# A change to a kernel

A Trainium2 kernel in raw Bass. Each change is traced through the code before it is run; then its result is given, and at the end why.

## The inputs

From the reference program:

~~~python
kernel_name = 'mk_xattn_ffn_d1_seqx_r4_d99a1c'
~~~

The reference program's inputs, by name, type and shape:

~~~text
x: float32 [2, 1024, 256]
ctx_1024: float32 [2, 154, 256]
mask_BxSxS2_bk0: bool [2, 1024, 154]
L0_xattn_Wq: float32 [256, 256]
L0_xattn_Wkv: float32 [256, 512]
L0_xattn_Wproj: float32 [256, 256]
L0_xattn_bproj: float32 [256]
L0_ffn_router_w: float32 [8, 256]
L0_ffn_w1: float32 [8, 256, 1024]
L0_ffn_b1: float32 [8, 1024]
L0_ffn_w2: float32 [8, 1024, 256]
L0_ffn_b2: float32 [8, 256]
~~~

## The kernel

This version passes the check below. Parts that the changes do not touch are left out, as marked.

~~~python
from contextlib import ExitStack
import concourse.bass as bass
from concourse import mybir
F32 = mybir.dt.float32
F32R = mybir.dt.float32r
BF16 = mybir.dt.bfloat16
I32 = mybir.dt.int32
U8 = mybir.dt.uint8
ALU = mybir.AluOpType
ACT = mybir.ActivationFunctionType
AX_X = mybir.AxisListType.X
P = 128
NEG = -1.0e30
EPS = 1e-5
# ... lines 15 to 19 left out
TT = 4
AU = 5
UN = 10
SLOTS = 2 * UN + 1
# ... lines 24 to 47 left out
MASK_AT = (21, 22)
MAX_AT = (18, 19, 19)
PLACE_AT = (63, 69, 79)
# ... lines 51 to 56 stand in the diff
    events = []
    def at(slot, rank, step, c, i):
        events.append((slot, rank, len(events), (step, c, i)))
    for c in range(4):
        t0 = SLOTS * c
        for i in range(2 * UN):
# ... lines 63 to 67 left out
        if c < 3:
# ... lines 69 to 71 left out
            for n in range(3):
                at(t0 + LAST_DIVIDE_AT[c][n], 2, "divide", c, (1, n, None))
            for t in range(TT):
                at(t0 + FOLD_AT[c][t], 3, "fold", c, t)
            at(t0 + FOLD_AT[c][-1], 3, "std", c, None)
            for i in range(3):
                at(t0 + ROUTE_AT[c] + i, 4, "pick", c, i)
            at(PLACE_AT[c], 7, "place", c, 0)
            at(SLOT_AT[c], 8, "slot", c, 0)
        if c == 0:
            at(KEYS_AT, 9, "keys", 1, 0)
            at(SPREAD_AT, 10, "spread", 1, 0)
            at(TURN_W_AT[0], 17, "turn_w", 0, 0)
            at(TURN_W_AT[1], 17, "turn_w", 0, 1)
            at(FUSE_AT, 18, "fuse", 0, 0)
            at(SIDE_AT[0], 19, "side", 1, 0)
            at(SIDE_TURN_AT[0], 20, "side_turn", 1, 0)
        if c < 2:
            at(t0 + STATS_AT[c], 11, "stats", c + 2, 0)
            at(t0 + NORM_AT[c], 12, "norm", c + 2, 0)
            at(t0 + TURN_AT[c], 14, "turn", c + 2, 0)
            at(t0 + PROJ_AT[c], 15, "proj", c + 2, 0)
# ... lines 94 to 99 stand in the diff
    return [step for slot, _, _, step in schedule() if min(slot // SLOTS, 3) == c]
def scan_steps():
    steps = []
    between = {1: [("norm", 1, 0)], 3: [("low", 0, 0)], 7: [("small", 0, 0)], 8: [("side", 0, 0)], 9: [("mask", 0, 0)], 10: [("side_turn", 0, 0)],
               11: [("turn", 1, 0)], 19: [("vals", 0, 0), ("mask", 1, 0)]}
    for n in range(TT * AU):
        steps.append(("scan", 0, n))
        steps += between.get(n, [])
    return steps + [("max", 0, 0)]
def tail_steps(c):
    steps = []
    for i in range(1 + TT):
        if i < TT:
# ... lines 113 to 119 stand in the diff
    def up(self, instruction):
        instruction.then_inc(self.semaphore, 1)
        self.n += 1
    def settle(self):
        self.engine.wait_ge(self.semaphore, self.n)
def small_jobs():
    jobs = []
# ... lines 127 to 153 left out
def turn_jobs(c):
    return [(("xT", c, k), "act") for k in range(2)]
def step_jobs(steps):
# ... lines 157 to 163 stand in the diff
            jobs += key_jobs(c)
        if step == "vals":
            jobs += [(("v", c), "act"), (("vr", c), "act")]
        if step == "proj":
            jobs += proj_jobs(c)
# ... lines 169 to 174 left out
        if step in ("fuse", "side"):
# ... lines 176 to 181 left out
def build(nc, x, ctx, mask, wq, wkv, wproj, bproj, router, w1, b1, w2, b2, out):
    B, N, D = x.shape
    M = ctx.shape[1]
    H = HEADS
    DH = D // H
    E, _, F = w1.shape
    KC = D // P
    HH = H // KC
    G = H // 2
    CH = 512
    NCH = B * N // CH
    PER_B = N // CH
    T = B * N // P
# ... lines 195 to 197 left out
    CAP = max(-(-3 * B * N // (2 * E)), 1)
    JT = CAP // P
    J = E * JT
    TURNS = ((0, 1), (2,))
    FC = F // P
    ROW = D + 4
    NTOK = B * N
    SCALE = float(DH) ** -0.5
    assert TT == CH // P and JT == 3 and D == 256 and NCH == 4 and 0 < MR < RP and CAP % P == 0 and E % 2 == 0 and H * DH == D
# ... lines 207 to 212 stand in the diff
    mask_t = mask.rearrange("b (t p) m -> p (b t) m", p=P)
    out_rows = out.rearrange("b n d -> (b n) d")
    out_t = out.rearrange("b (t p) d -> p (b t) d", p=P)
    rows = nc.dram_tensor("rows", [NTOK, ROW], F32, kind="Internal").ap()
    rows_t = rows.rearrange("(t p) d -> p t d", p=P)
    k_dram = nc.dram_tensor("k_dram", [B, 2, D, MP], F32, kind="Internal").ap()
    jobs = small_jobs()
    job_at = {name: n for n, (name, _) in enumerate(jobs)}
    with ExitStack() as stack:
# ... lines 222 to 226 left out
        def sem(name):
            return stack.enter_context(nc.semaphore(name))
        bank = [stack.enter_context(nc.psum_tensor(f"bank{i}", [P, 512], F32)) for i in range(8)]
        a_bank, st_bank, o_bank, small_bank = bank[0:2], bank[2:4], bank[4:6], bank[6:8]
        t_bank, y_bank, h_bank = bank[0:2], bank[2:4], bank[4:8]
        ident = sb("ident", [P, P])
        xr = sb("xr", [P, T, ROW])
# ... lines 234 to 243 left out
        w1_sb = [sb("w1_sb0", [P, KC, F])]
        w2_sb = [sb("w2_sb0", [P, FC, D])]
        attention = ExitStack()
        sa = make(attention)
# ... lines 248 to 253 left out
        onesb = sa("onesb", [P, P], BF16)
        trib = sa("trib", [P, P], BF16)
        wq_sb = sa("wq_sb", [P, KC, D])
        wkv_sb = sa("wkv_sb", [P, KC, 2 * D])
        wp_sb = sa("wp_sb", [P, KC, D + E])
# ... lines 259 to 264 left out
        sides = sa("sides", [P, T, E])
# ... lines 266 to 270 left out
        headsel = sa("headsel", [P, HH])
        pairsel = sa("pairsel", [P, 2, P])
        zero = sa("zero", [P, 1])
# ... lines 274 to 283 stand in the diff
        k_lo = sa("k_lo", [P, KC, MP], F32R)
        v_main = [sa(f"v_main{b}", [P, H, RP]) for b in range(B)]
        v_rest = [sa(f"v_rest{b}", [P, H // 4, 4, RP]) for b in range(B)]
        mask_sb = sa("mask_sb", [P, T, M], U8)
        negm = sa("negm", [P, T, P + 4 * RP], BF16)
        maskT = [sa(f"maskT{i}", [P, 2, CH], BF16) for i in range(2)]
        stats = sa("stats", [P, TT, 6])
        stats1 = sa("stats1", [P, TT, 6])
# ... lines 292 to 304 left out
        rz = sa("rz", [P, 2, CH // RP])
        attt = sa("attt", [P, CH // RP, RP])
        att = sa("att", [P, KC, CH])
# ... lines 308 to 314 stand in the diff
        best = sa("best", [P, TT])
        onehot = sa("onehot", [P, T, E], BF16)
# ... lines 317 to 326 stand in the diff
        what = spare[:, T * P:T * (P + 2 * J)].rearrange("p (t c j) -> p t c j", t=T, c=2)
        jsel = spare[:, T * (P + 2 * J):T * (P + 3 * J)].rearrange("p (t j) -> p t j", t=T)
        attention.close()
        w1_hi, w1_lo, w2_hi, w2_lo = [], [], [], []
        for s_ in range(2):
            w1_hi.append(sb(f"w1_hi{s_}", [P, KC, F], F32R))
# ... lines 333 to 349 left out
        l_qs = [sem(f"l_qs{i}") for i in range(2)]
        l_max = [sem(f"l_max{i}") for i in range(2)]
        l_kd = sem("l_kd")
        l_rows, l_out, l_b2 = sem("l_rows"), sem("l_out"), sem("l_b2")
        l_w1 = [sem(f"l_w1_{s}") for s in range(2)]
        l_w2 = [sem(f"l_w2_{s}") for s in range(2)]
        l_first = [sem(f"l_first{j}") for j in range(JT)]
        l_gather = [sem(f"l_gather{s}") for s in range(2)]
        l_store = [sem(f"l_store{j}") for j in range(JT)]
        pool_step, dve_step = sem("pool_step"), sem("dve_step")
        consts_made, mask_made, xn_made, rstd_made, xb_made, keys_zeroed, maxima_zeroed, std_made = (
            sem("consts_made"), sem("mask_made"), sem("xn_made"), sem("rstd_made"), sem("xb_made"), sem("keys_zeroed"),
            sem("maxima_zeroed"), sem("std_made"))
        small_full, small_act, small_dve = sem("small_full"), sem("small_act"), sem("small_dve")
        scan_full, scan_read = sem("scan_full"), sem("scan_read")
# ... lines 365 to 377 stand in the diff
        h_full, h_made, y_made = sem("h_full"), sem("h_made"), sem("y_made")
        y_full = [sem(f"y_full{j}") for j in range(JT)]
        def unit_of(u):
# ... lines 381 to 383 left out
        def act_count(name):
            return sum(who == "act" for _, who in jobs[:job_at[name] + 1])
        def dve_count(name):
            return sum(who == "dve" for _, who in jobs[:job_at[name] + 1])
        def small(name):
            return small_bank[job_at[name] % 2]
# ... lines 390 to 399 left out
        def _(sp):
# ... lines 401 to 416 left out
            def proj(c):
                sp.wait_ge(qhi_made, KC * (c + 1))
                if c >= 2:
                    sp.wait_ge(st_full, 2 * UN * (c - 1))
                for blk in (0, 2, 1):
                    if blk == 1:
                        sp.wait_ge(qlo_made, KC * (c + 1))
# ... lines 424 to 427 left out
            def maxima(c):
                sp.wait_ge(small_act, act_count(("max", c)))
                if c < 2:
                    sp.wait_ge(maxima_zeroed, c + 1)
                if c >= 2:
                    sp.wait_ge(st_full, 2 * UN * (c - 1))
# ... lines 434 to 442 stand in the diff
            def load_w2(e, s):
                sp.dma_start(w2_sb[s][:, :, :], w2[e].rearrange("(k p) d -> p k d", p=P)).then_inc(l_w2[s], 16)
            load_x(0)
            sp.dma_start(ctx_sb[:, :, 0, :], ctx[:, 0:P, :].rearrange("b p d -> p b d")).then_inc(l_ctx, 16)
            sp.dma_start(ctx_sb[0:MR, :, 1, :], ctx[:, P:M, :].rearrange("b p d -> p b d")).then_inc(l_ctx, 16)
            sp.dma_start(wkv_sb[:, :, :], wkv.rearrange("(k p) d -> p k d", p=P)).then_inc(l_wkv, 16)
            sp.dma_start(r_sb[:, :], router).then_inc(l_router, 16)
            load_x(1)
            sp.dma_start(wq_sb[:, :, :], wq.rearrange("(k p) d -> p k d", p=P)).then_inc(l_wq, 16)
            sp.dma_start(mask_sb[:, :, :], mask_t).then_inc(l_mask, 16)
            sp.dma_start(wp_sb[:, :, 0:D], wproj.rearrange("(k p) d -> p k d", p=P)).then_inc(l_small, 16)
            sp.dma_start(bp_sb[:, :], bproj.rearrange("(a d) -> a d", a=1).to_broadcast([P, D])).then_inc(l_small, 16)
            sp.dma_start(b1_sb[:, :], b1.rearrange("e (f p) -> (e f) p", p=P)).then_inc(l_small, 16)
# ... lines 456 to 492 left out
        def _(pool):
            steps = Count(pool, pool_step)
            p = nc.gpsimd
            def make_consts():
# ... lines 497 to 500 left out
                steps.up(p.affine_select(out=ident[:, :], in_=ident[:, :], compare_op=ALU.not_equal, fill=1.0,
                                         base=0, pattern=[[-1, P]], channel_multiplier=1))
# ... lines 503 to 506 left out
                steps.up(p.affine_select(out=headsel[:, :], in_=headsel[:, :], compare_op=ALU.is_ge, fill=0.0,
                                         base=0, pattern=[[-DH, HH]], channel_multiplier=1))
                steps.settle()
                steps.up(p.affine_select(out=headsel[:, :], in_=headsel[:, :], compare_op=ALU.is_ge, fill=0.0,
                                         base=DH - 1, pattern=[[DH, HH]], channel_multiplier=-1))
# ... lines 512 to 515 left out
                p.memset(spent[:, :], 0.0).then_inc(consts_made, 1)
# ... lines 517 to 519 left out
            def make_more_consts():
# ... lines 521 to 523 left out
                steps.up(p.affine_select(out=trib[:, :], in_=onesb[:, :], compare_op=ALU.is_ge, fill=0.0,
                                         base=-1, pattern=[[1, P]], channel_multiplier=-1))
                steps.up(p.affine_select(out=pairsel[:, :, :], in_=pairsel[:, :, :], compare_op=ALU.is_equal, fill=0.0,
                                         base=-96, pattern=[[-1, 2], [0, P]], channel_multiplier=1))
                steps.settle()
                p.memset(spent[:, :], 0.0).then_inc(consts_made, 1)
# ... lines 530 to 542 stand in the diff
                steps.up(p.memset(xr[:, :, D + 2:ROW], 0.0))
                steps.up(p.memset(b2_row[:, :], 0.0))
                pool.wait_ge(l_b2, 48)
# ... lines 546 to 562 left out
            def make_mask(c):
                sl = slice(c * TT, (c + 1) * TT)
# ... lines 565 to 567 left out
            def make_rest_mask(c):
                sl = slice(c * TT, (c + 1) * TT)
# ... lines 570 to 597 left out
            def center():
# ... lines 599 to 610 left out
                p.tensor_tensor(r_sb[:, :], r_sb[:, :], r_half[:, 0:1].to_broadcast([E, D]), ALU.add).then_inc(centered, 1)
            def selectors(b):
                pool.wait_ge(mask_made, b + 2)
                pool.wait_ge(keys_zeroed, b + 1)
                steps.up(p.tensor_copy(ks_main[b][96:P, :, :, :], pairsel[96:P, :, :].unsqueeze(1).to_broadcast([P - 96, G, 2, P])))
                steps.settle()
                to = ks_rest[b][96:P, :, 0:2 * RP].rearrange("p g (a m) -> p g a m", a=2)
                steps.up(p.tensor_copy(to, pairsel[96:P, :, 0:RP].unsqueeze(1).to_broadcast([P - 96, G, 2, RP])))
                steps.settle()
# ... lines 620 to 627 stand in the diff
                pool.wait_ge(small_dve, dve_count(("side_turn", c)))
                sl = slice(c * TT, (c + 1) * TT)
                p.tensor_tensor(sides[:, sl, :], sides[:, sl, :], cb[:, :].unsqueeze(1).to_broadcast([P, TT, E]), ALU.add).then_inc(side_made, 1)
# ... lines 631 to 647 left out
            for stage, c in STAGES:
# ... lines 649 to 664 left out
                if stage == "mix":
                    run(mix_steps(c))
# ... lines 667 to 673 stand in the diff
                    fs = slice(n * FC // 4, (n + 1) * FC // 4)
                    p.tensor_tensor(w2_lo[e % 2][:, fs, :], w2_sb[e % 2][:, fs, :], w2_hi[e % 2][:, fs, :].bitcast(F32),
                                    ALU.subtract).then_inc(w2lo_made, 1)
            def gather(e):
                if e >= 4 or e == 3:
                    pool.wait_ge(l_gather[e % 2], 16 * JT * ((e - 1) // 2 if e % 2 == 0 else e // 2))
                for j in range(JT * e, JT * (e + 1)):
# ... lines 681 to 687 stand in the diff
                if e + 2 < E:
                    gather(e + 2)
                if e + 1 < E:
                    low2(e + 1)
                for j in range(JT):
                    pool.wait_ge(y_made, JT * e + j + 1)
                    p.indirect_dma_start(out_rows, bass.IndirectOffsetOnAxis(ap=tok_store[:, JT * e + j:JT * e + j + 1], axis=0),
                                         xg[:, JT * e + j, 0:D], None, bounds_check=NTOK - 1, oob_is_err=False).then_inc(l_store[j], 16)
# ... lines 696 to 698 left out
        def _(pe):
            mm, tr = nc.tensor.matmul, nc.tensor.transpose
            def open_small(name):
                n = job_at[name]
                if n >= 2:
                    before = jobs[n - 2][0]
                    if jobs[n - 2][1] == "act":
                        pe.wait_ge(small_act, act_count(before))
                    else:
                        pe.wait_ge(small_dve, dve_count(before))
                return small(name)
# ... lines 710 to 855 left out
            def fuse():
# ... lines 857 to 861 left out
                ins.then_inc(small_full, 1)
            def side_(c):
                pe.wait_ge(small_act, act_count(("rT",)))
                pe.wait_ge(small_act, act_count(("xT", c, KC - 1)))
                ps = open_small(("side", c))
                for k in range(KC):
                    for t in range(TT):
                        ins = mm(ps[RP * t:RP * (t + 1), 0:P], rT[:, k, :], xT[:, k, t * P:(t + 1) * P], start=(k == 0), stop=(k == KC - 1),
                                 skip_group_check=True)
                ins.then_inc(small_full, 1)
            def side_turn(c):
                pe.wait_ge(small_act, act_count(("side", c)))
# ... lines 874 to 885 stand in the diff
                    if step == "scores":
                        scores(c, i)
# ... lines 888 to 899 left out
                    if step == "small":
                        turn_small()
                    if step == "place":
                        place(c)
                    if step == "slot":
                        slot(c)
                    if step == "scan":
                        scan(c, i)
                    if step == "fold":
                        fold(c, i)
                    if step == "turn_w":
                        turn_w(i)
                    if step == "fuse":
# ... lines 913 to 921 left out
            def turn_small():
                pe.wait_ge(l_small, 48)
                pe.wait_ge(centered, 1)
                ps = open_small(("rT",))
                for k in range(KC):
                    ins = tr(ps[:, k * E:(k + 1) * E], r_sb[:, k * P:(k + 1) * P], ident[0:E, 0:E])
                ins.then_inc(small_full, 1)
# ... lines 929 to 940 stand in the diff
                    terms.append((onesb, onehot[:, t0 + t, :].unsqueeze(1).to_broadcast([P, TT - 1 - t, E]), t + 1))
                for n, (w, which, t) in enumerate(terms):
                    ins = mm(ps[:, t * E:width], w[:, :], which, start=(n == 0), stop=(n == len(terms) - 1), skip_group_check=True)
                ins.then_inc(small_full, 1)
            def slot(c):
                if c == 0:
                    pe.wait_ge(scan_read, TT * AU * NCH)
# ... lines 948 to 1046 left out
        def _(act):
            a = nc.scalar
            def full(name):
                act.wait_ge(small_full, job_at[name] + 1)
                return small(name)
# ... lines 1052 to 1100 left out
            def maxima(c):
# ... lines 1102 to 1104 left out
                a.activation(nmT[:, :], ps[0:H, :], ACT.Copy, scale=-1.0).then_inc(small_act, 1)
            def exponentials(c, i):
                n = 2 * UN * c + i
                hf, u = divmod(n, UN)
                act.wait_ge(st_full, n + 1)
                if hf:
                    act.wait_ge(pv_done, 3 * (hf - 1) + pv_batch_of(u) + 1)
                a.activation(pt[:, n % UN, :], st_bank[n % 2][:, :], ACT.Exp, scale=SCALE).then_inc(exp_done, 1)
            def turned_w(n):
                ps = full(("turn_w", n))
                if n == 0:
                    a.activation(wpT[:, :, 0:KC, :], ps[:, :].rearrange("p (k a n) -> p k a n", k=KC, a=KC), ACT.Copy).then_inc(small_act, 1)
                else:
                    a.activation(wpT[:, :, KC, :], ps[:, :].rearrange("p (k a n) -> p k a n", k=KC, a=KC)[:, :, 0, :], ACT.Copy).then_inc(small_act, 1)
            def fused():
# ... lines 1120 to 1133 stand in the diff
                        exponentials(c, i)
                    if step == "turn":
                        turned_x(c)
# ... lines 1137 to 1148 left out
                    if step == "small":
                        ps = full(("rT",))
                        a.activation(rT[:, :, 0:E], ps[:, 0:KC * E].rearrange("p (k e) -> p k e", e=E), ACT.Copy).then_inc(small_act, 1)
                        ps = full(("b1T",))
                        a.activation(b1T[:, :], ps[:, 0:E * FC], ACT.Copy).then_inc(small_act, 1)
                    if step == "turn_w":
                        turned_w(i)
                    if step == "fuse":
# ... lines 1157 to 1162 stand in the diff
                        maxima(c)
            def zero_maxima(i):
                a.activation(qs[i][96:P, :, :], zero[96:P, 0:1].unsqueeze(2).to_broadcast([P - 96, G, CH]), ACT.Copy).then_inc(maxima_zeroed, 1)
            act.wait_ge(consts_made, 1)
            zero_maxima(0)
            for stage, c in STAGES:
# ... lines 1169 to 1178 left out
                if stage == "scan":
                    run(scan_steps())
                    zero_maxima(1)
# ... lines 1182 to 1192 stand in the diff
                    a.activation(warm[:, :], zero[:, 0:1], ACT.Gelu)
            def turned(e, s):
                for part_, js in enumerate(TURNS):
# ... lines 1196 to 1199 left out
                    a.activation(to, src, ACT.Copy).then_inc(gT_made, 1)
# ... lines 1201 to 1225 left out
            def high1(s):
# ... lines 1227 to 1238 left out
        def _(dve):
            steps = Count(dve, dve_step)
            v = nc.vector
            def full(name):
                dve.wait_ge(small_full, job_at[name] + 1)
                return small(name)
# ... lines 1245 to 1309 left out
            def divide(c, half, n, t):
                hf = 2 * c + half
                t0, t1 = (0, TT) if t is None else (t, t + 1)
# ... lines 1313 to 1328 left out
                if n == 2:
                    if half == 0 and c:
                        dve.wait_ge(small_full, job_at[("fold", c - 1, TT - 1)] + 1)
                    v.transpose(att[:, half, toks], attt[:, blks, :].rearrange("p k j -> p (k j)")).then_inc(att_made, t1 - t0)
            def fold(c, t):
                if t == 0:
                    dve.wait_ge(xb_made, c + 1)
                    dve.wait_ge(side_made, c + 1)
                    if c:
                        dve.wait_ge(gate_made, c)
# ... lines 1339 to 1355 stand in the diff
                sl = slice(c * TT, (c + 1) * TT)
                v.tensor_tensor(sides[:, sl, :], ps[:, 0:P].rearrange("p (t j) -> p t j", j=RP)[:, :, 0:E],
                                std1[:, sl].unsqueeze(2).to_broadcast([P, TT, E]), ALU.mult).then_inc(small_dve, 1)
# ... lines 1359 to 1365 stand in the diff
                                    ALU.subtract).then_inc(below_made, 1)
                if i == 1:
                    dve.wait_ge(below_made, c + 1)
                    if c == 0:
                        dve.wait_ge(consts_made, 3)
                    steps.up(v.scalar_tensor_tensor(out=rank[:, :, :], in0=below[:, :, :], scalar=0.0, in1=first[:, :, :],
                                                    op0=ALU.is_ge, op1=ALU.mult))
                    steps.settle()
                    steps.up(v.tensor_reduce(best[:, :], rank[:, :, :], AX_X, ALU.max))
                    steps.settle()
                    v.tensor_tensor(onehot[:, sl, :], rank[:, :, :], best[:, :].unsqueeze(2).to_broadcast([P, TT, E]),
                                    ALU.is_equal).then_inc(onehot_made, 1)
                    if c < NCH - 1:
                        dve.wait_ge(onehot_made, c + 1)
# ... lines 1380 to 1388 stand in the diff
                    steps.settle()
                    v.reciprocal(xr[:, sl, D + 2], lsum[:, :]).then_inc(gate_made, 1)
            def run(list_):
                for step, c, i in list_:
                    if step == "stats":
# ... lines 1394 to 1401 stand in the diff
                        scan(c, i)
                    if step == "max":
                        maxima(c)
                    if step == "divide":
                        divide(c, *i)
# ... lines 1407 to 1410 left out
                    if step == "pick":
                        pick(c, i)
                    if step == "place":
                        place(c)
                    if step == "proj":
# ... lines 1416 to 1451 stand in the diff
                dve.wait_ge(slots_full, 1)
                v.tensor_scalar(tok_load[:, :], a_bank[0][:, 0:J], FAR, float(NTOK - 1), ALU.add, ALU.min).then_inc(tok_made, 1)
                steps.up(v.tensor_scalar(tok_store[:, :], a_bank[0][:, 0:J], FAR, None, ALU.add))
                for m in range(1, JT):
                    steps.up(v.tensor_scalar(past[:, m - 1, :], a_bank[1][0:1, 0:E], float(m * P + 1), None, ALU.is_ge))
# ... lines 1457 to 1462 left out
            def low1(s, n, quarter):
                if quarter == 0:
                    dve.wait_ge(w1hi_made, n)
                fs = slice(quarter * (F // 4), (quarter + 1) * (F // 4))
                v.tensor_tensor(w1_lo[s][:, :, fs], w1_sb[s][:, :, fs], w1_hi[s][:, :, fs].bitcast(F32), ALU.subtract).then_inc(w1lo_made, 1)
            def low2(s, n):
                dve.wait_ge(w2hi_made, n)
                for q in range(4):
                    fs = slice(q * FC // 4, (q + 1) * FC // 4)
# ... lines 1472 to 1488 left out
                    fill()
            def normalise_first(j):
                dve.wait_ge(l_first[j], 16)
# ... lines 1492 to 1506 stand in the diff
                dve.wait_ge(t_full, e * len(TURNS))
                for j in range(JT):
                    r = xg[:, e * JT + j, :]
                    v.tensor_scalar(gn[:, s, j, :], r[:, 0:D], r[:, D:D + 1], r[:, D + 1:D + 2],
                                    ALU.subtract, ALU.mult).then_inc(gn_made, 1)
            def turned_part(e, s, part_):
# ... lines 1513 to 1515 left out
                v.tensor_tensor(to, src, turned_aps(gT_hi, s, part_, js)[0].bitcast(F32), ALU.subtract).then_inc(gTlo_made, 1)
# ... lines 1517 to 1552 left out
def kernel(**inputs):
# ... lines 1554 to 1559 left out
    for name in _INS:
        a = _np.ascontiguousarray(inputs[name])
        arrays[f"in_{name}_dram"] = a
        args.append(nc.dram_tensor(f"in_{name}_dram", a.shape, _mybir.dt.from_np(a.dtype), kind="ExternalInput").ap())
    for i, (shape, dtype) in enumerate(_OUTS):
        dt = _mybir.dt.from_np(_np.dtype(dtype))
        args.append(nc.dram_tensor(f"out_{i}_dram", shape, dt, kind="ExternalOutput").ap())
# ... lines 1567 to 1569 left out
~~~

## The check

Each version is built for the chip and then run in the instruction-level simulator with its race detector on. The run must end, and the outputs must be finite and agree with the reference within bounds. A version can fail by a data race, a semaphore race, a deadlock, NaN or inf, wrong values, a read of memory that it has not written, or a refusal by the build. The simulator fills memory that was never written with NaN and refuses most reads of bytes that still belong to an earlier tile.

## Change 1, to the kernel above

~~~diff
--- before.py
+++ after.py
@@ -51,6 +51,8 @@
 SLOT_AT = (72, 74, 94)
 TURN_W_AT = (0, 0)
 FUSE_AT = 1
+HIGH1_AT = (4, 6, 8, 10)
+LOW1_AT = (11, 13, 15, 17)
 SIDE_AT = (4, 14, 21)
 SIDE_TURN_AT = (6, 16, 22)
 def schedule():
@@ -94,6 +96,9 @@
             at(t0 + MASK_AT[c], 16, "mask", c + 2, 0)
             at(t0 + SIDE_AT[c + 1], 19, "side", c + 2, 0)
             at(t0 + SIDE_TURN_AT[c + 1], 20, "side_turn", c + 2, 0)
+    for q in range(4):
+        at(3 * SLOTS + HIGH1_AT[q], 22, "high1", 3, q)
+        at(3 * SLOTS + LOW1_AT[q], 22, "low1", 3, q)
     assert SLOT_AT[0] < SLOT_AT[1] < SLOT_AT[2] and PLACE_AT[0] < PLACE_AT[1] < PLACE_AT[2]
     return sorted(events)
 def mix_steps(c):
@@ -113,7 +118,7 @@
             steps += [("divide", c, (1, n, i)) for n in range(3)]
         if i:
             steps += [("fold", c, i - 1), ("std", c, i - 1)]
-    return steps + [("pick", c, i) for i in range(3)] + [("place", c, 0), ("slot", c, 0)]
+    return steps + [("pick", c, 0), ("pick", c, 1), ("place", c, 0), ("slot", c, 0)]
 class Count:
     def __init__(self, engine, semaphore):
         self.engine, self.semaphore, self.n = engine, semaphore, 0
@@ -157,7 +162,7 @@
     jobs = []
     for step, c, t in steps:
         if step in ("fold", "place"):
-            jobs.append(((step, c, t), "dve"))
+            jobs.append(((step, c, t), "act" if step == "fold" and c == 3 else "dve"))
         if step == "turn":
             jobs += turn_jobs(c)
         if step == "keys":
@@ -207,6 +212,8 @@
     KS_DMAS = 16 * 3 * 2 * 2
     QS_DMAS = 16 * 3 * 4
     FAR = float(2 * NTOK)
+    WHOLE = float(2 ** 23)
+    assert E * CAP < 2 ** 22
     HB = 4
     B2R = 2 * RP + E
     x_t = x.rearrange("b (t p) d -> p (b t) d", p=P)
@@ -274,10 +281,11 @@
         neghalf = sa("neghalf", [P, TT])
         var2 = sa("var2", [P, TT])
         lane = sa("lane", [P, P])
-        part = sa("part", [P, 1])
-        tilefirst = sa("tilefirst", [P, T, J])
         first = sa("first", [P, TT, E])
-        ebase = sa("ebase", [P, T, E])
+        ebase = sa("ebase", [P, E], BF16)
+        limit = sa("limit", [P, E])
+        lane128 = sa("lane128", [P, J])
+        parts = sa("parts", [P, T, 2, J], BF16)
         ctx_sb = sa("ctx_sb", [P, B, 2, D])
         ctxT = sa("ctxT", [P, KC, MP])
         k_hi = sa("k_hi", [P, KC, MP], F32R)
@@ -308,7 +316,6 @@
         lg = sa("lg", [P, TT, E])
         lmax = sa("lmax", [P, TT])
         below = sa("below", [P, TT, E])
-        scaled = sa("scaled", [P, TT, E])
         lex = sa("lex", [P, TT, E])
         lsum = sa("lsum", [P, TT])
         rank = sa("rank", [P, TT, E])
@@ -317,10 +324,13 @@
         count = sa("count", [P, E])
         before = sa("before", [P, NCH - 1, E], BF16)
         cum = sa("cum", [P, T, E])
-        ebs = sa("ebs", [P, T, E])
+        lims = sa("lims", [P, TT, E])
+        last = sa("last", [P, TT])
+        low7 = sa("low7", [P, TT], I32)
+        row = sa("row", [P, T])
         pos = sa("pos", [P, T])
         jslot = sa("jslot", [P, T])
-        over = sa("over", [P, T, JT])
+        over = sa("over", [P, TT])
         b2_left = ot[0:B2R, 0, 0:D]
         spare = negm[:, :, :].rearrange("p t m -> p (t m)")
         psel = spare[:, 0:T * P].rearrange("p (t m) -> p t m", t=T)
@@ -365,13 +375,12 @@
         st_full, exp_done, pv_done, pv_turned, att_made = sem("st_full"), sem("exp_done"), sem("pv_done"), sem("pv_turned"), sem("att_made")
         qhi_made, qlo_made, khi_made, kdhi_made, klo_made = (
             sem("qhi_made"), sem("qlo_made"), sem("khi_made"), sem("kdhi_made"), sem("klo_made"))
-        values_filled, sel_made, max_made, scaled_made = sem("values_filled"), sem("sel_made"), sem("max_made"), sem("scaled_made")
+        values_filled, sel_made, max_made, tail_read = sem("values_filled"), sem("sel_made"), sem("max_made"), sem("tail_read")
         mask_main_made = sem("mask_main_made")
-        xn_dve, var_made, rstd1_made, var2_made = sem("xn_dve"), sem("var_made"), sem("rstd1_made"), sem("var2_made")
+        xn_dve, var_made, rstd1_made, aggr_made = sem("xn_dve"), sem("var_made"), sem("rstd1_made"), sem("aggr_made")
         centered, dev_made, side_made = sem("centered"), sem("dev_made"), sem("side_made")
         below_made, lex_made, gate_made, onehot_made, before_made, what_made, slots_full, tok_made, more_made = (
             sem("below_made"), sem("lex_made"), sem("gate_made"), sem("onehot_made"), sem("before_made"), sem("what_made"), sem("slots_full"), sem("tok_made"), sem("more_made"))
-        gathers_issued = sem("gathers_issued")
         gn_made, t_full, gT_made = sem("gn_made"), sem("t_full"), sem("gT_made")
         w1hi_made, w1lo_made, w2hi_made, w2lo_made, hlo_made, gTlo_made = (
             sem("w1hi_made"), sem("w1lo_made"), sem("w2hi_made"), sem("w2lo_made"), sem("hlo_made"), sem("gTlo_made"))
@@ -434,9 +443,16 @@
                 for a in range(2):
                     sp.dma_start(qs[c % 2][96 + a:97 + a, :, :].bitcast(F32), nmT[a:H:2, :].bitcast(F32)).then_inc(l_max[c % 2], 16)
             def store_rows(c):
-                sp.wait_ge(gate_made, c + 1)
                 sl = slice(c * TT, (c + 1) * TT)
-                sp.dma_start(rows_t[:, sl, :], xr[:, sl, :]).then_inc(l_rows, 16)
+                if c < NCH - 1:
+                    sp.wait_ge(gate_made, c + 1)
+                    sp.dma_start(rows_t[:, sl, :], xr[:, sl, :]).then_inc(l_rows, 16)
+                else:
+                    for t in range(TT):
+                        sp.wait_ge(small_act, act_count(("fold", c, t)))
+                        sp.dma_start(rows_t[:, c * TT + t, 0:D], xr[:, c * TT + t, 0:D]).then_inc(l_rows, 16)
+                    sp.wait_ge(gate_made, c + 1)
+                    sp.dma_start(rows_t[:, sl, D:ROW], xr[:, sl, D:ROW]).then_inc(l_rows, 16)
                 sp.dma_start(out_t[:, sl, :], xr[:, sl, 0:D]).then_inc(l_out, 16)
             def load_w1(e, s):
                 sp.dma_start(w1_sb[s][:, :, :], w1[e].rearrange("(k p) f -> p k f", p=P)).then_inc(l_w1[s], 16)
@@ -530,13 +546,17 @@
             def make_late_consts():
                 steps.up(p.iota(lane[:, :], pattern=[[1, P]], base=0, channel_multiplier=0,
                                 allow_small_or_imprecise_dtypes=True))
-                steps.up(p.iota(part[:, :], pattern=[[0, 1]], base=0, channel_multiplier=1,
-                                allow_small_or_imprecise_dtypes=True))
-                steps.up(p.iota(tilefirst[:, :, :], pattern=[[P, T], [0, J]], base=-int(FAR), channel_multiplier=0,
-                                allow_small_or_imprecise_dtypes=True))
                 steps.up(p.iota(first[:, :, :], pattern=[[0, TT], [-1, E]], base=E, channel_multiplier=0,
                                 allow_small_or_imprecise_dtypes=True))
-                steps.up(p.iota(ebase[:, :, :], pattern=[[0, T], [JT, E]], base=0, channel_multiplier=0,
+                steps.up(p.iota(ebase[:, :], pattern=[[JT, E]], base=0, channel_multiplier=0,
+                                allow_small_or_imprecise_dtypes=True))
+                steps.up(p.iota(limit[:, :], pattern=[[CAP, E]], base=CAP + int(WHOLE), channel_multiplier=0,
+                                allow_small_or_imprecise_dtypes=True))
+                steps.up(p.iota(lane128[:, :], pattern=[[P, J]], base=int(WHOLE), channel_multiplier=0,
+                                allow_small_or_imprecise_dtypes=True))
+                steps.up(p.iota(parts[:, :, 0, :], pattern=[[0, T], [0, J]], base=0, channel_multiplier=1,
+                                allow_small_or_imprecise_dtypes=True))
+                steps.up(p.iota(parts[:, :, 1, :], pattern=[[P, T], [0, J]], base=-int(FAR), channel_multiplier=0,
                                 allow_small_or_imprecise_dtypes=True))
                 for e in range(E):
                     steps.up(p.memset(bits[:, :, e:e + 1], float(4 ** e)))
@@ -620,8 +640,10 @@
                 pool.engine_nop().then_inc(sel_made, 1)
             def std_x1(c, t):
                 first_, last_ = (0, TT) if t is None else (t, t + 1)
-                pool.wait_ge(var2_made, c * TT + last_)
+                pool.wait_ge(aggr_made, c * TT + last_)
                 sl = slice(c * TT + first_, c * TT + last_)
+                steps.up(p.tensor_scalar(var2[:, first_:last_], xr[:, sl, D + 1], EPS, None, ALU.add))
+                steps.settle()
                 p.tensor_tensor(xr[:, sl, D + 1], var2[:, first_:last_], neghalf[:, first_:last_], ALU.pow).then_inc(rstd_made, last_ - first_)
             def side_bias(c):
                 pool.wait_ge(small_act, act_count(("fuse", 0)))
@@ -667,7 +689,7 @@
                 if stage == "tail":
                     run(tail_steps(c))
             pool.wait_ge(tok_made, 1)
-            pool.wait_ge(l_rows, 16 * NCH)
+            pool.wait_ge(l_rows, 16 * (NCH + TT))
             def low2(e):
                 pool.wait_ge(w2hi_made, e + 1)
                 for n in range(4):
@@ -681,7 +703,6 @@
                     p.indirect_dma_start(xg[:, j, :], None, rows, bass.IndirectOffsetOnAxis(ap=tok_load[:, j:j + 1], axis=0),
                                          bounds_check=NTOK - 1, oob_is_err=False).then_inc(l_gather[e % 2] if e else l_first[j], 16)
             gather(0)
-            pool.engine_nop().then_inc(gathers_issued, 1)
             gather(1)
             pool.wait_ge(l_out, 16 * NCH)
             for e in range(E):
@@ -874,12 +895,22 @@
                 ps = open_small(("side_turn", c))
                 tr(ps[:, 0:P], side[:, :], ident[:, :]).then_inc(small_full, 1)
             def fold(c, t):
-                pe.wait_ge(att_made, TT * (2 * c + 1) + t + 1)
                 if c == 0 and t == 0:
                     pe.wait_ge(small_act, act_count(("fuse", 0)))
                 ps = open_small(("fold", c, t))
+                if c == NCH - 1:
+                    tt = c * TT + t
+                    if t == 0:
+                        pe.wait_ge(xb_made, NCH)
+                        pe.wait_ge(side_made, NCH)
+                    if t >= 2:
+                        pe.wait_ge(tail_read, t - 1)
+                    mm(ps[:, 0:D], ident[:, :], xr[:, tt, 0:D], start=True, stop=False, skip_group_check=True)
+                    mm(ps[:, D:D + E], ident[:, :], sides[:, tt, :], start=False, stop=False, skip_group_check=True)
+                pe.wait_ge(att_made, TT * (2 * c + 1) + t + 1)
                 for k in range(KC):
-                    ins = mm(ps[:, 0:D + E], att[:, k, t * P:(t + 1) * P], wp_sb[:, k, :], start=(k == 0), stop=(k == KC - 1))
+                    ins = mm(ps[:, 0:D + E], att[:, k, t * P:(t + 1) * P], wp_sb[:, k, :], start=(k == 0 and c < NCH - 1), stop=(k == KC - 1),
+                             skip_group_check=True)
                 ins.then_inc(small_full, 1)
             def run(steps):
                 for step, c, i in steps:
@@ -929,12 +960,14 @@
                 ps = open_small(("b1T",))
                 tr(ps[:, 0:E * FC], b1_sb[:, :], ident[0:E * FC, 0:E * FC]).then_inc(small_full, 1)
             def place(c):
+                if c == 0:
+                    pe.wait_ge(consts_made, 3)
                 pe.wait_ge(onehot_made, c + 1)
                 if c:
                     pe.wait_ge(before_made, c)
                 ps = open_small(("place", c, 0))
                 t0, width = c * TT, TT * E
-                terms = [(trib, onehot[:, t0:t0 + TT, :], 0)]
+                terms = [(trib, onehot[:, t0:t0 + TT, :], 0), (onesb, ebase[:, :].unsqueeze(1).to_broadcast([P, TT, E]), 0)]
                 if c:
                     terms.append((onesb, before[:, c - 1, :].unsqueeze(1).to_broadcast([P, TT, E]), 0))
                 for t in range(TT - 1):
@@ -1120,14 +1153,31 @@
                 ps = full(("fuse", 0))
                 a.activation(wp_sb[:, :, D:D + E], ps[:, 0:KC * E].rearrange("p (a e) -> p a e", e=E), ACT.Copy)
                 a.activation(cb[:, :], ps[:, KC * E:(KC + 1) * E], ACT.Copy).then_inc(small_act, 1)
+            def first_high1(quarter):
+                if quarter == 0:
+                    act.wait_ge(l_w1[0], 16)
+                    act.wait_ge(st_full, 2 * UN * (NCH - 1))
+                fs = slice(quarter * (F // 4), (quarter + 1) * (F // 4))
+                ins = a.activation(w1_hi[0][:, :, fs], w1_sb[0][:, :, fs], ACT.Copy)
+                if quarter == 3:
+                    ins.then_inc(w1hi_made, 1)
             def sided(c):
                 ps = full(("side", c))
                 if c:
                     act.wait_ge(small_full, job_at[("side_turn", c - 1)] + 1)
                 a.activation(side[:, :], ps[:, 0:P], ACT.Copy).then_inc(small_act, 1)
+            def folded(c, t):
+                if t == 0:
+                    act.wait_ge(onehot_made, c)
+                ps = full(("fold", c, t))
+                a.activation(lg[:, t, :], ps[:, D:D + E], ACT.Copy)
+                a.activation(xr[:, c * TT + t, 0:D], ps[:, 0:D], ACT.Copy).then_inc(small_act, 1)
             def likely(c):
-                act.wait_ge(scaled_made, c + 1)
-                a.activation(lex[:, :, :], scaled[:, :, :], ACT.Exp).then_inc(lex_made, 1)
+                act.wait_ge(below_made, c + 1)
+                act.wait_ge(rstd_made, (c + 1) * TT)
+                for t in range(TT):
+                    ins = a.activation(lex[:, t, :], below[:, t, :], ACT.Exp, scale=xr[:, c * TT + t, D + 1:D + 2])
+                ins.then_inc(lex_made, 1)
             def run(steps):
                 for step, c, i in steps:
                     if step == "scores":
@@ -1157,6 +1207,10 @@
                         fused()
                     if step == "side":
                         sided(c)
+                    if step == "high1":
+                        first_high1(i)
+                    if step == "fold" and c == NCH - 1:
+                        folded(c, i)
                     if step == "pick" and i == 1:
                         likely(c)
                     if step == "max":
@@ -1182,11 +1236,9 @@
                 if stage == "mix":
                     run(mix_steps(c))
                 if stage == "split":
-                    act.wait_ge(l_w1[0], 16)
                     act.wait_ge(l_w2[0], 16)
                     act.wait_ge(st_full, 2 * UN * NCH)
                     act.wait_ge(pv_done, 3 * 2 * NCH)
-                    a.activation(w1_hi[0][:, :, :], w1_sb[0][:, :, :], ACT.Copy).then_inc(w1hi_made, 1)
                     a.activation(w2_hi[0][:, :, :], w2_sb[0][:, :, :], ACT.Copy).then_inc(w2hi_made, 1)
                 if stage == "tail":
                     run(tail_steps(c))
@@ -1339,17 +1391,17 @@
                         dve.wait_ge(onehot_made, c)
                 ps = full(("fold", c, t))
                 tt = c * TT + t
+                if c == NCH - 1:
+                    v.bn_stats(stats1[:, t, :], ps[:, 0:D]).then_inc(tail_read, 1)
+                    dve.wait_ge(tail_read, t + 1)
+                    v.bn_aggr(xr[:, tt, D:D + 2], stats1[:, t, :]).then_inc(aggr_made, 1)
+                    return
                 v.tensor_tensor(lg[:, t, :], ps[:, D:D + E], sides[:, tt, :], ALU.add)
                 v.tensor_tensor(xr[:, tt, 0:D], ps[:, 0:D], xr[:, tt, 0:D], ALU.add).then_inc(small_dve, 1)
                 dve.wait_ge(small_dve, dve_count(("fold", c, t)))
                 steps.up(v.bn_stats(stats1[:, t, :], xr[:, tt, 0:D]))
                 steps.settle()
-                steps.up(v.bn_aggr(xr[:, tt, D:D + 2], stats1[:, t, :]))
-            def std(c, t):
-                first_, last_ = (0, TT) if t is None else (t, t + 1)
-                steps.settle()
-                sl = slice(c * TT + first_, c * TT + last_)
-                v.tensor_scalar(var2[:, first_:last_], xr[:, sl, D + 1], EPS, None, ALU.add).then_inc(var2_made, last_ - first_)
+                v.bn_aggr(xr[:, tt, D:D + 2], stats1[:, t, :]).then_inc(aggr_made, 1)
             def side_turn(c):
                 ps = full(("side_turn", c))
                 dve.wait_ge(dev_made, c + 1)
@@ -1359,7 +1411,10 @@
             def pick(c, i):
                 sl = slice(c * TT, (c + 1) * TT)
                 if i == 0:
-                    dve.wait_ge(small_dve, dve_count(("fold", c, TT - 1)))
+                    if c < NCH - 1:
+                        dve.wait_ge(small_dve, dve_count(("fold", c, TT - 1)))
+                    else:
+                        dve.wait_ge(small_act, act_count(("fold", c, TT - 1)))
                     steps.up(v.tensor_reduce(lmax[:, :], lg[:, :, :], AX_X, ALU.max))
                     steps.settle()
                     v.tensor_tensor(below[:, :, :], lg[:, :, :], lmax[:, :].unsqueeze(2).to_broadcast([P, TT, E]),
@@ -1380,9 +1435,6 @@
                         steps.up(v.tensor_reduce(count[:, :], onehot[:, 0:(c + 1) * TT, :].rearrange("p t e -> p e t"), AX_X, ALU.add))
                         steps.settle()
                         v.tensor_copy(before[:, c, :], count[:, :]).then_inc(before_made, 1)
-                    dve.wait_ge(rstd_made, (c + 1) * TT)
-                    v.tensor_tensor(scaled[:, :, :], below[:, :, :], xr[:, sl, D + 1].unsqueeze(2).to_broadcast([P, TT, E]),
-                                    ALU.mult).then_inc(scaled_made, 1)
                 if i == 2:
                     dve.wait_ge(lex_made, c + 1)
                     steps.up(v.tensor_reduce(lsum[:, :], lex[:, :, :], AX_X, ALU.add))
@@ -1394,8 +1446,6 @@
                         stats_(c)
                     if step == "norm":
                         norm(c)
-                    if step == "std":
-                        std(c, i)
                     if step == "low":
                         proj(c)
                     if step == "scan":
@@ -1416,36 +1466,37 @@
                         proj(c)
                     if step == "keys":
                         keys(c)
+                    if step == "low1":
+                        low1(0, 1, i)
                     if step == "spread":
                         for half in range(KC):
                             spread(c, half)
             def place(c):
                 sl = slice(c * TT, (c + 1) * TT)
+                dve.wait_ge(onehot_made, c + 1)
+                steps.up(v.tensor_tensor(lims[:, :, :], onehot[:, sl, :], limit[:, :].unsqueeze(1).to_broadcast([P, TT, E]), ALU.mult))
+                steps.settle()
+                steps.up(v.tensor_reduce(last[:, :], lims[:, :, :], AX_X, ALU.add))
                 ps = full(("place", c, 0))
-                dve.wait_ge(onehot_made, c + 1)
-                v.tensor_tensor(cum[:, sl, :], ps[:, 0:TT * E].rearrange("p (t e) -> p t e", e=E), onehot[:, sl, :],
-                                ALU.mult).then_inc(small_dve, 1)
-                steps.up(v.tensor_tensor(ebs[:, sl, :], ebase[:, sl, :], onehot[:, sl, :], ALU.mult))
+                v.scalar_tensor_tensor(out=cum[:, sl, :], in0=ps[:, 0:TT * E].rearrange("p (t e) -> p t e", e=E), scalar=WHOLE,
+                                       in1=onehot[:, sl, :], op0=ALU.add, op1=ALU.mult).then_inc(small_dve, 1)
                 dve.wait_ge(small_dve, dve_count(("place", c, 0)))
-                steps.settle()
                 steps.up(v.tensor_reduce(pos[:, sl], cum[:, sl, :], AX_X, ALU.add))
-                steps.up(v.tensor_reduce(jslot[:, sl], ebs[:, sl, :], AX_X, ALU.add))
-                steps.settle()
-                for m in range(1, JT + 1):
-                    steps.up(v.tensor_scalar(over[:, sl, m - 1], pos[:, sl], float(m * P), None, ALU.is_ge))
-                steps.settle()
-                for m in range(1, JT + 1):
-                    steps.up(v.tensor_tensor(jslot[:, sl], jslot[:, sl], over[:, sl, m - 1], ALU.add))
-                    steps.up(v.scalar_tensor_tensor(out=pos[:, sl], in0=over[:, sl, m - 1], scalar=-float(P) if m < JT else float(NTOK),
-                                                    in1=pos[:, sl], op0=ALU.mult, op1=ALU.add))
-                    steps.settle()
+                steps.settle()
+                steps.up(v.tensor_scalar(low7[:, :], pos[:, sl].bitcast(I32), P - 1, None, ALU.bitwise_and))
+                steps.up(v.tensor_tensor(over[:, :], pos[:, sl], last[:, :], ALU.is_ge))
+                steps.settle()
+                if c == NCH - 1:
+                    pick(c, 2)
+                steps.up(v.tensor_tensor(jslot[:, sl], pos[:, sl], low7[:, :], ALU.subtract))
+                steps.up(v.scalar_tensor_tensor(out=row[:, sl], in0=over[:, :], scalar=float(NTOK), in1=low7[:, :], op0=ALU.mult, op1=ALU.add))
+                steps.settle()
+                steps.up(v.tensor_tensor(jsel[:, sl, :], lane128[:, :].unsqueeze(1).to_broadcast([P, TT, J]),
+                                         jslot[:, sl].unsqueeze(2).to_broadcast([P, TT, J]), ALU.is_equal))
                 steps.up(v.tensor_tensor(psel[:, sl, :], lane[:, :].unsqueeze(1).to_broadcast([P, TT, P]),
-                                         pos[:, sl].unsqueeze(2).to_broadcast([P, TT, P]), ALU.is_equal))
-                steps.up(v.tensor_tensor(jsel[:, sl, :], lane[:, 0:J].unsqueeze(1).to_broadcast([P, TT, J]),
-                                         jslot[:, sl].unsqueeze(2).to_broadcast([P, TT, J]), ALU.is_equal))
-                steps.settle()
-                steps.up(v.tensor_scalar(what[:, sl, 0, :], jsel[:, sl, :], part[:, 0:1], None, ALU.mult))
-                steps.up(v.tensor_tensor(what[:, sl, 1, :], jsel[:, sl, :], tilefirst[:, sl, :], ALU.mult))
+                                         row[:, sl].unsqueeze(2).to_broadcast([P, TT, P]), ALU.is_equal))
+                steps.settle()
+                steps.up(v.tensor_tensor(what[:, sl, :, :], jsel[:, sl, :].unsqueeze(2).to_broadcast([P, TT, 2, J]), parts[:, sl, :, :], ALU.mult))
                 steps.settle()
                 dve.engine_nop().then_inc(what_made, 1)
             def fill():
@@ -1492,15 +1543,10 @@
                 v.tensor_scalar(gn[:, 0, j, :], xg[:, j, 0:D], xg[:, j, D:D + 1], xg[:, j, D + 1:D + 2],
                                 ALU.subtract, ALU.mult).then_inc(gn_made, 1)
             def first_tokens():
-                dve.wait_ge(gathers_issued, 1)
-                low1(0, 1, 0)
-                low1(0, 1, 1)
                 normalise_first(0)
                 normalise_first(1)
-                low1(0, 1, 2)
                 turned_part(0, 0, 0)
                 normalise_first(2)
-                low1(0, 1, 3)
                 turned_part(0, 0, 1)
             def normalise(e, s, uses):
                 dve.wait_ge(l_gather[s], uses * (16 * JT))
~~~

### Trace

1. Hunks in order.
- `HIGH1_AT`, `LOW1_AT`: four `high1` and four `low1` steps in chunk 3, slots 67..73 and 74..80.
- `mix_steps`/`tail_steps`: `("pick",c,2)` leaves the tail. The `fold` jobs of c=3 become "act".
- Constants: `WHOLE`=2^23. `part` and `tilefirst` go; `ebase` becomes bf16 [P,E]; `limit`, `lane128` and `parts` are added.
- `scaled` and `ebs` go; `lims`, `last`, `low7` and `row` are added; `over` shrinks.
- Semaphores: `scaled_made`, `var2_made` and `gathers_issued` go; `tail_read` and `aggr_made` are added.
- SP: rows of chunk 3 are stored in five DMAs.
- Pool: new iotas; `std_x1` adds EPS itself; the `l_rows` wait changes.
- PE: `fold` of chunk 3 adds xr and sides through ident; `place` adds an ebase term.
- ACT: `first_high1`, `folded` and a new `likely`; the w1_hi copy leaves split.
- DVE: `fold`, `pick`, `place`, `low1` and `first_tokens` change.

2. Fold of chunk 3 on PE. `mm(ps[:,0:D], ident, xr..., start=True)` clears the bank's bits and writes columns 0..255. `mm(ps[:,D:D+E], ident, sides..., start=False)` finds clear bits and overwrites. The att products use start=False, since `k == 0 and c < NCH - 1` is false, and they add on both ranges. All operands are fp32 and ident.T @ xr = xr. `xb_made` and `side_made` are both awaited at NCH before t=0. For c<3 the start flag is as before.

3. Bank reuse. Can PE overwrite a bank that DVE still reads? The job's reader is now ACT, so `open_small` covers ACT only. At t=2, `tail_read >= 1` covers tile 0; at t=3, `>= 2` covers tile 1. Tiles 0 and 1 reuse banks of older jobs with ordinary waits. `place(3)` takes the bank of fold (3,2); PE waits `onehot_made >= 4`, which DVE raises after its own `dve.wait_ge(tail_read, 4)`. Every reuse has its reader behind it.

4. ACT and DVE on one fold bank. Both wait for `small_full` of that job; then `bn_stats(stats1, ps[:, 0:D])` and `folded`'s two activations read the same bank. No printed line orders the two readers. The Trainium skill's PSUM page says two different engines on one bank and quadrant collide on silicon, reads against reads included. In bytes, neither writes what the other reads. Whether the race detector counts a read pair cannot be read from the code, so this stays an open risk.

5. Writes of `folded`. It writes `xr[:, tt, 0:D]` after PE's reads (small_full) and beside `bn_aggr`'s D:D+2, which is disjoint. For `lg`, the t=0 wait `onehot_made >= 3` follows DVE's `below_made` wait in pick(2,1), so the old lg reads are finished. `lg` for t=3 reaches pick through `small_act`: the lg activation precedes the incrementing one on the in-order ACT queue, and pick(3,0) waits for fold (3,3).

6. Removed waits on `var2`, `scaled` and `rstd_made`. Pool waits `aggr_made >= c*TT + last_`; increments are one per tile, 16 in all. It writes var2, settles, then does the pow. Does chunk 3's var2 write race chunk 2's pow read? pow raises `rstd_made`, ACT `likely` waits for it and raises `lex_made`, DVE pick(2,2) waits and raises `gate_made`, and fold(3,0) waits `gate_made >= 3` before raising aggr. Ordered. The same chain protects `stats1`, `below` and `lex` against reuse. `likely` also waits `below_made`, which it reads, and its pointer scale is fp32 xr column D+1.

7. Row stores. l_rows: 3 DMAs for c<3, 4 tiles, 1 for D:ROW, so 8*16 = 128 = `16 * (NCH + TT)`. The last one waits `gate_made >= 4`, which lies after rstd. The out store of columns 0:D follows all four small_act waits on the same SP.

8. Place arithmetic. ebase = JT*e on 128 partitions under onesb gives 128*3*e = CAP*e. Adding 2^23 and masking by onehot gives 2^23+p, exact below 2^24. The low seven bits of its pattern are p mod 128; `pos - low7` is 2^23+128*j, matching `lane128`. Overflow is p >= CAP*(e+1), matching `limit` base CAP+WHOLE; row then gains 2048 and matches no lane. `parts` holds 0..127 and 128t-4096, all exact in bf16, and ebase is a small integer. Their sum keeps the old token value, with FAR added later.

9. Legality of the new operands. `bitwise_and` runs on int32 views with an int immediate; the Trainium skill's Vector page on raw-bit mode says an immediate is a raw pattern there. How the builder encodes `P - 1` is not printed. `what` uses three free dimensions for tensor_tensor, the 2 with step 0 on jsel; out and parts have equal shape.

10. Waits in place. `onehot_made` precedes lims; settles stand between lims, last, pos, low7/over, row/jslot and jsel/psel. PE's first `place` waits `consts_made >= 3` for ebase; DVE had that wait in pick(0,1). pick(3,2), called inside place(3), waits `lex_made 4`, which ACT raises and which needs only below from DVE's earlier pick(3,0) and rstd from Pool: no cycle. The step counts follow the `up` calls.

11. Early w1 split. w1_hi is allocated after `attention.close()`, so it lies on attention buffers. Before, ACT waited st_full 80 and pv_done; now `st_full >= 60` and l_w1. w1_lo is written from slot 74, where before it came after the gathers. Are those bytes dead at chunk 3? The old split already wrote w1_hi ahead of the tail, so its bytes were not the tail's wp_sb or onesb. The threshold 60 fits buffers last used by chunk 2's scores. The allocation lines (first attention buffers, w1_lo's place) are left out, so neither overlap nor safety can be shown. w1_sb[0] sits outside attention.

12. Progress of w1. ACT's st_full 60 was already reached by earlier exponentials. high1's last quarter (slot 73) raises w1hi_made to 1; low1 at 74 waits for 1. w1lo_made still gets four increments, as from the removed calls. Removing `gathers_issued` leaves first_tokens guarded by `l_first`, behind tok_made and all l_rows.

13. Tail cycles. PE fold 2 needs DVE bn_stats of tile 0, which follows only earlier divides; DVE fold needs PE fold; ACT fold needs onehot 3. No loop closes.

14. Weighing. Nothing printed gives a certain fault. The riskiest new access is the w1_hi/w1_lo write over attention space, held by `act.wait_ge(st_full, 2 * UN * (NCH - 1))`; after it comes the unordered ACT/DVE read pair on the fold bank. Either would appear as a data race. The forecast is a pass with that reservation.

Verdict before the run: it passes the check (chance of passing: 66 in 100).

### Result

The version failed with a data race.

~~~text
PsumBankConflict: PSUM bank conflict (core 0): Activation READ(bank6) and the earlier DVE READ(bank6) both use PSUM bank 6, partitions 0-31, and nothing orders them: the earlier instruction is DVE instruction #319 and engine Activation is only synchronized with DVE instructions through #313.
Prior Instruction I-5482 : DVE BNStats wait:S[small_full]>=63 out=[dt.float32@stats1_set:[[24, 128], [1, 6]]] in=[dt.float32@bank6_set:[[512, 128], [1, 256]]]  update:S[tail_read]++1
Current Instruction I-4169 : ACT Activation wait:S[small_full]>=63 out=[dt.float32@lg_set:[[32, 128], [1, 8]]] in=[dt.float32@bank6_set+256:[[512, 128], [1, 8]], 0, 1, 0] func=ActivationFunctionType.Copy 
~~~

## Trying a fix

Step 4 found this pair: DVE #319 is `bn_stats` of a chunk-3 fold, and ACT's `lg` copy, synchronized only through #313, reads bank6 after the same `small_full` 63. The new `folded` must wait for that fold's `tail_read`, for every `t`; DVE already raises it.

~~~diff
--- before.py
+++ after.py
@@ -1171,4 +1171,5 @@
                     act.wait_ge(onehot_made, c)
                 ps = full(("fold", c, t))
+                act.wait_ge(tail_read, t + 1)
                 a.activation(lg[:, t, :], ps[:, D:D + E], ACT.Copy)
                 a.activation(xr[:, c * TT + t, 0:D], ps[:, 0:D], ACT.Copy).then_inc(small_act, 1)
~~~

`bn_stats` of fold `t` raises `tail_read` to `t + 1` on completion, so both ACT copies follow DVE's read of the bank. DVE's fold waits for nothing from the same ACT fold, so no loop closes; counts and space stay. The main remaining risk is a second race the first one hid, above all the early `w1_hi` and `w1_lo` writes, since the allocation lines of `w1_lo` and of the first attention buffers are left out. A pass is likelier than not. Chance of passing: 77 in 100.

The patched version passed the check.

The run confirms that `act.wait_ge(tail_read, t + 1)` orders the two readers and closes no loop; the feared second race did not show in it, and the patched version was not run on a chip. The patch cures the fault. It gives up the overlap of ACT's copies with `bn_stats` of the same tile. PE's own `tail_read` wait in `fold` stays, though its `small_act` wait now implies it. No other printed place needs mending.

## Why change 1 failed

The rule works by bank and quadrant, not by bytes: the Trainium skill's PSUM page counts reads against reads and disjoint columns too. Before the change DVE alone read each fold product, so there was no second engine's read to order against its own. A chip would be exposed too: by that page, overlapping ScalarE and VectorE reads of one bank and quadrant raise `PSUM_COLLISION` and mostly return wrong data. Overlap is likely, since one count readies both (not run).

The trace in hindsight. Step 4 found the exact pair and the rule, and noted that "No printed line orders the two readers". It then fell back on "In bytes, neither writes what the other reads" and left open whether the detector counts read pairs. The list of failures names a data race without saying whether a bank conflict counts as one, but the rule that step 4 itself cites includes reads against reads. Two waits on the same `small_full` count, with no semaphore that orders one of these reads behind the other, showed the hazard before the run.

Step 14 then wrote "Nothing printed gives a certain fault" and ranked this pair below the w1 split, for which no printed overlap had been shown. That ranking was backwards: the patched version leaves the early w1 split as it was, and it passed.

Step 3 checks when PE may reuse the bank, which is a separate question from the two readers' mutual order. Step 11 states that the old split ran "ahead of the tail", but the order of `STAGES` is not printed, so that was an assumption. Step 10 lists a settle between `last` and `pos`, where the code has none; the settle after `pos` covers both before `over` reads them, so no fault follows from it.

To carry over. When a change lets a second engine read or write a PSUM bank in the same 32-partition quadrant, look for semaphores that order the two accesses, directly or through a chain. A shared wait on the producer does not order them, and neither disjoint columns nor both being reads excuses them.
